# A change to a kernel

A Trainium2 kernel in Tile for eight cores. Each change is traced through the code before it is run; then its result is given, and at the end why.

## The reference

~~~python
import numpy as np
import jax
import jax.numpy as jnp
def _softmax(x, axis=-1):
    return jax.nn.softmax(x, axis=axis)
def _gelu(x):
    return jax.nn.gelu(x, approximate=True)
def _silu(x):
    return jax.nn.silu(x)
def _sigmoid(x):
    return jax.nn.sigmoid(x)
def _layernorm(x, axis=-1, eps=1e-5):
    m = jnp.mean(x, axis=axis, keepdims=True)
    v = jnp.var(x, axis=axis, keepdims=True)
    return (x - m) / jnp.sqrt(v + eps)
def _scatter_add(tgt, idx, src, axis=0):
    return tgt.at[idx].add(src)
def _segment_sum(src, seg, n):
    return jax.ops.segment_sum(src, seg, n)
kernel_name = 'mk_adj_resnorm_d2_adj_512_d5411a'
def setup_float32(seed: int = 0):
    np.random.seed(seed)
    _w = jnp.asarray
    def _rec_inputs():
        import jax
        import jax.numpy as jnp
        _gk = jax.random.key(0)
        x = -0.0002928 + 1 * jax.random.normal(jax.random.fold_in(_gk, 1), (4096, 512), jnp.float32)
        _a = jax.random.bernoulli(jax.random.fold_in(_gk, 2), 0.00390625, (4096, 4096))
        _a = jnp.logical_or(_a, jnp.swapaxes(_a, -1, -2))
        _a = jnp.logical_or(_a, jnp.eye(4096, dtype=bool))
        _af = _a.astype(jnp.float32)
        _af = _af * jax.random.uniform(jax.random.fold_in(_gk, 3), (4096, 4096), jnp.float32, 0.05, 5.41998)
        adj = _af
        return x, adj
    x, adj = _rec_inputs()
    def _L0_gnn_setup():
        import jax, jax.numpy as jnp
        import numpy as np
        N = 8192
        D = 512
        key = jax.random.key(0)
        ks = jax.random.split(key, 6)
        s = 1.0 / np.sqrt(D)
        return {'x': jax.random.normal(ks[0], (N, D), jnp.float32), 'spatial_encoding': jax.random.normal(ks[1], (N, N), jnp.float32), 'edge_encoding': jax.random.normal(ks[2], (N, N), jnp.float32), 'Wq': jax.random.normal(ks[3], (D, D), jnp.float32) * s, 'bq': jnp.zeros((D,), jnp.float32), 'Wk': jax.random.normal(ks[4], (D, D), jnp.float32) * s, 'bk': jnp.zeros((D,), jnp.float32), 'Wv': jax.random.normal(ks[5], (D, D), jnp.float32) * s, 'bv': jnp.zeros((D,), jnp.float32)}
    _L0_gnn_all = _L0_gnn_setup()
    _L0_gnn_in = {k: v for k, v in _L0_gnn_all.items() if k in ('Wq', 'bq', 'Wk', 'bk', 'Wv', 'bv', )}
    del _L0_gnn_all
    def _L1_gnn_setup():
        import jax, jax.numpy as jnp
        import numpy as np
        N, NFEAT, NHID = (10000, 512, 128)
        key = jax.random.key(0)
        k_x, k_adj, k_w1, k_b1, k_w2, k_b2 = jax.random.split(key, 6)
        x = jax.random.normal(k_x, (N, NFEAT), dtype=jnp.float32)
        adj = jax.random.uniform(k_adj, (N, N), dtype=jnp.float32)
        s1 = 1.0 / np.sqrt(NHID)
        s2 = 1.0 / np.sqrt(NFEAT)
        W1 = jax.random.uniform(k_w1, (NFEAT, NHID), minval=-s1, maxval=s1, dtype=jnp.float32)
        b1 = jax.random.uniform(k_b1, (NHID,), minval=-s1, maxval=s1, dtype=jnp.float32)
        W2 = jax.random.uniform(k_w2, (NHID, NFEAT), minval=-s2, maxval=s2, dtype=jnp.float32)
        b2 = jax.random.uniform(k_b2, (NFEAT,), minval=-s2, maxval=s2, dtype=jnp.float32)
        return {'x': x, 'adj': adj, 'W1': W1, 'b1': b1, 'W2': W2, 'b2': b2}
    _L1_gnn_all = _L1_gnn_setup()
    _L1_gnn_in = {k: v for k, v in _L1_gnn_all.items() if k in ('W1', 'b1', 'W2', 'b2', )}
    del _L1_gnn_all
    return {
        "x": x,
        "adj": adj,
        "L0_gnn_Wq": _L0_gnn_in["Wq"],
        "L0_gnn_bq": _L0_gnn_in["bq"],
        "L0_gnn_Wk": _L0_gnn_in["Wk"],
        "L0_gnn_bk": _L0_gnn_in["bk"],
        "L0_gnn_Wv": _L0_gnn_in["Wv"],
        "L0_gnn_bv": _L0_gnn_in["bv"],
        "L1_gnn_W1": _L1_gnn_in["W1"],
        "L1_gnn_b1": _L1_gnn_in["b1"],
        "L1_gnn_W2": _L1_gnn_in["W2"],
        "L1_gnn_b2": _L1_gnn_in["b2"],
    }
def reference_float32(x, adj, L0_gnn_Wq, L0_gnn_bq, L0_gnn_Wk, L0_gnn_bk, L0_gnn_Wv, L0_gnn_bv, L1_gnn_W1, L1_gnn_b1, L1_gnn_W2, L1_gnn_b2):
    import jax
    import jax.numpy as jnp
    def _L0_gnn_ref(x, spatial_encoding, edge_encoding, Wq, bq, Wk, bk, Wv, bv):
        import jax, jax.numpy as jnp
        import numpy as np
        N = 8192
        D = 512
        q = x @ Wq.T + bq
        k = x @ Wk.T + bk
        v = x @ Wv.T + bv
        scale = 1.0 / jnp.sqrt(jnp.asarray(q.shape[-1], q.dtype))
        a = q @ k.T * scale + spatial_encoding + edge_encoding
        attn = jax.nn.softmax(a, axis=-1)
        return attn @ v
    def _L1_gnn_ref(x, adj, W1, b1, W2, b2):
        import jax, jax.numpy as jnp
        import numpy as np
        N, NFEAT, NHID = (10000, 512, 128)
        h = jax.nn.relu(adj @ (x @ W1) + b1)
        out = adj @ (h @ W2) + b2
        return out
    x = _layernorm(x + _L0_gnn_ref(x, adj, adj, L0_gnn_Wq, L0_gnn_bq, L0_gnn_Wk, L0_gnn_bk, L0_gnn_Wv, L0_gnn_bv), axis=-1)
    x = _layernorm(x + _L1_gnn_ref(x, adj, L1_gnn_W1, L1_gnn_b1, L1_gnn_W2, L1_gnn_b2), axis=-1)
    return x
_drawn_inputs = setup_float32
def setup_float32(seed=0):
    import zlib
    import numpy as np
    out = dict(_drawn_inputs(seed))
    spreads = {'L0_gnn_bq': (0.0, 0.396), 'L0_gnn_bk': (0.0, 2.0), 'L0_gnn_bv': (0.0, 0.1)}
    factors = {'L1_gnn_b1': 23.096, 'L1_gnn_b2': 64.0}
    for name, (base, spread) in spreads.items():
        noise = np.random.default_rng([zlib.crc32(name.encode()), seed]).standard_normal(out[name].shape)
        drawn = base * np.exp(spread * noise) if base else spread * noise
        out[name] = jnp.asarray(drawn.astype(out[name].dtype))
    for name, factor in factors.items():
        out[name] = (out[name] * factor).astype(out[name].dtype)
    return out
def setup_inputs():
    return {k: jnp.asarray(v).astype(jnp.bfloat16) for k, v in setup_float32(0).items()}
def reference(**inputs):
    out = reference_float32(**{k: v.astype(jnp.float32) for k, v in inputs.items()})
    return jax.tree.map(lambda v: v.astype(jnp.bfloat16), out)
~~~

## The kernel

This version passes the check below.

~~~python
from concourse import mybir
import concourse.bass as bass
from concourse.masks import make_identity
from concourse.dve_ops import TENSOR_ADD_SAT
from concourse.libnrt import PhysicalAddress, get_dma_mask_from_physical, logical_to_physical_core_id
BF = mybir.dt.bfloat16
F32 = mybir.dt.float32
I32 = mybir.dt.int32
ALU = mybir.AluOpType
AF = mybir.ActivationFunctionType
ENG = mybir.EngineType
CORES = ("core_a", "core_b", "hbm")
GROUPS = [list(range(8))]
EPS = 1e-5
HALF_SCALE = 0.5 / 512 ** 0.5
LAG = 10
NM = 32 - LAG
WARM = 5
NS = 30
CLAMP = 35.0
SUM_LO, SUM_HI = 1e-20, 1e30
PARTIES = [(0, (1, 2)), (0, (4, 5, 6)), (1, (0,)), (0, (3, 7)),
           (1, (1, 2)), (1, (4, 5, 6)), (1, (3, 7)),
           (2, (0, 1, 2)), (2, (4, 5, 6)), (2, (3, 7)),
           (3, (0, 1, 2)), (3, (4, 5, 6)), (3, (3, 7))]
def party(v, rank):
    k = [u == v and rank in ranks for u, ranks in PARTIES if ranks != (0,)].index(True)
    return k if k < 4 else 4 + k
def input_shard_spec():
    return {"adj": (CORES, None), "L0_gnn_Wk": (None, ("core_b", "hbm")), "L0_gnn_Wq": (None, "core_a")}
def kernel(tc, ins, outs):
    nc = tc.nc
    x, adj = ins["x"], ins["adj"]
    out = outs[0]
    with tc.sbuf_pool(name="keep", bufs=1) as keep, tc.psum_pool(name="ps", bufs=8) as ps:
        def bank(shape, dt, name):
            return ps.tile(shape, dt, name=name, tag="bank")
        stage_cm = tc.sbuf_pool(name="stage", bufs=1)
        stage = stage_cm.__enter__()
        wq = keep.tile([128, 4, 256], BF, name="wq", tag="a")
        wk = stage.tile([128, 4, 128], BF, name="wk")
        xo = stage.tile([128, 4, 512], BF, name="xo")
        xs = stage.tile([128, 512], BF, name="xs")
        xq = stage.tile([128, 3, 4, 128], BF, name="xq")
        bq = stage.tile([128, 4], BF, name="bq")
        pid = nc.scalar.partition_id()
        def x_tiles(p):
            half = nc.s_assert_within(p >> 2, 0, 1)
            quarter = nc.s_assert_within(p & 3, 0, 3)
            v = x[:, :].rearrange("(s q p u) d -> q u p s d", s=4, q=2, u=4)
            return v[bass.ds(half, 1), bass.ds(quarter, 1)].rearrange("q u p s d -> p (q u s) d")
        def load_xo(eng, p, h):
            eng.dma_start(out=xo[:, :, 256 * h:256 * h + 256],
                          in_=x[bass.ds(p * 512, 512), 256 * h:256 * h + 256].rearrange("(p v) d -> p v d", v=4))
        load_xo(nc.scalar, pid, 0)
        nc.scalar.dma_start(out=xs[:], in_=x_tiles(pid)[:, 0, :])
        load_xo(nc.scalar, pid, 1)
        eps = keep.tile([128, 1], F32, name="eps")
        nc.vector.memset(eps[:], EPS)
        e0 = stage.tile([128, 1], F32, name="e0")
        nc.scalar.activation(e0[:], eps[:], AF.Exp)
        nc.sync.dma_start(out=wk[:], in_=ins["L0_gnn_Wk"][:, :].rearrange("(p k) d -> p k d", k=4))
        for k in (0, 2):
            nc.sync.dma_start(out=wq[:, k:k + 2, :], in_=ins["L0_gnn_Wq"][:, :].rearrange("(p k) d -> p k d", k=4)[:, k:k + 2, :])
        nc.sync.dma_start(out=bq[:], in_=ins["L0_gnn_bq"][:].rearrange("(p k) -> p k", k=4))
        pid_sp = nc.sync.partition_id()
        ident = keep.tile([128, 128], BF, name="ident")
        make_identity(nc, ident[:])
        ones = keep.tile([128, 128], BF, name="ones")
        nc.gpsimd.memset(ones[:], 1.0)
        warm = stage.tile([128, 512], BF, name="warm", tag="bv_r")
        nc.vector.memset(warm[:], 0.0)
        warm_ps = bank([128, 512], F32, "warm_ps")
        for _ in range(WARM):
            nc.tensor.matmul(warm_ps[:], lhsT=warm[:, 0:128], rhs=warm[:], start=True, stop=True)
        XT = keep.tile([128, 32, 512], BF, name="XT", tag="xt")
        xn = keep.tile([128, 32, 512], BF, name="xn")
        adjT = keep.tile([128, 32, 512], BF, name="adjT")
        PT = keep.tile([128, 32, 512], BF, name="PT")
        acc = keep.tile([128, 2, 512], F32, name="acc")
        for h in range(2):
            nc.gpsimd.memset(acc[:, h, :], 0.0)
        qT = keep.tile([128, 4, 512], BF, name="qT")
        xoT = stage.tile([128, 4, 512], BF, name="xoT", tag="c")
        wvt = keep.tile([128, 4, 512], BF, name="wvt")
        w1 = keep.tile([128, 4, 128], BF, name="w1")
        w2 = stage.tile([128, 512], BF, name="w2")
        w2c = keep.tile([128, 512], BF, name="w2c")
        b1b = keep.tile([128, 128], BF, name="b1b")
        b2b = stage.tile([128, 512], BF, name="b2b")
        b2c = keep.tile([128, 512], BF, name="b2c")
        xb = keep.tile([128, 4, 512], F32, name="xb")
        sums = keep.tile([128, 4], F32, name="sums")
        rcp = keep.tile([128, 4], F32, name="rcp")
        ob = [keep.tile([128, 4, 128], BF, name=f"ob{v}") for v in range(4)]
        def load_quads(name, src, c0, as_=None):
            if as_ is None:
                as_ = stage.tile([128, 16, 128], BF, name=name, tag="as", bufs=3)
            for a in range(4):
                c1 = c0 + 128 * a
                nc.sync.dma_start(out=as_[32 * a:32 * a + 32],
                                  in_=src[:, c1:c1 + 128].rearrange("(b c) f -> c b f", c=32))
            return as_
        def load_adj(r, as_=None):
            return load_quads(f"as{r}", adj, 512 * r, as_)
        def xcols(t, d):
            return xn[:, t, :].rearrange("p (q u) -> p u q", u=4)[:, d, :]
        def load_xn(r, lo=0, hi=4):
            nc.sync.dma_start(out=xn[:, 4 * r + lo:4 * r + hi, :],
                              in_=x[512 * r:512 * r + 512, :].rearrange("(p v) d -> p v d", v=4)[:, lo:hi, :])
        def spread(dst, u, as_):
            nc.vector.transpose(out=dst.rearrange("p (b c) -> p b c", c=32),
                                in_=as_[:].rearrange("p b (q u) -> p b u q", u=4)[:, :, u, :])
        def center(src, dst, name):
            st = stage.tile([128, 6], F32, name=f"st_{name}")
            mv = stage.tile([128, 2], F32, name=f"mv_{name}")
            nc.vector.bn_stats(out=st[:], in_=src[:])
            nc.vector.bn_aggr(out=mv[:], in_=st[:])
            nc.vector.tensor_scalar(out=dst[:], in0=src[:], scalar1=mv[:, 0:1], scalar2=0.0, op0=ALU.subtract, op1=ALU.add)
        sends = {}
        def transpose_tile(s, tp=None):
            xm = stage.tile([128, 512], BF, name=f"xm{s}", tag="xm", bufs=2)
            if s == 0:
                for m in range(4):
                    nc.tensor.transpose(tp[:, m, :], xs[:].rearrange("p (q m) -> p m q", m=4)[:, m, :], ident[:])
                nc.scalar.copy(xm[:], tp[:].rearrange("p m q -> p (m q)"))
            else:
                nc.vector.transpose(out=xm[:].rearrange("p (u b c) -> p u b c", u=4, c=32),
                                    in_=xq[:, s - 1].rearrange("p b (q u) -> p u b q", u=4))
            sends[s] = xm
        def send_tile(cc, s):
            inc = cc.remote_dma_broadcast_einops(XT[:, 8 * s:8 * s + 8, :], sends[s][:], remote_sem=cc.sems[s],
                                                 repeat="R p f -> S p R f")
            cc.wait_inc(cc.sems[s], inc, acquire=[XT[:, 8 * s:8 * s + 8, :]])
        def scores(t, name, sp=None, ms=range(4)):
            if sp is None:
                sp = bank([128, 512], F32, name)
            for m in ms:
                nc.tensor.matmul(sp[:], lhsT=XT[:, t, 128 * m:128 * m + 128], rhs=qT[:, m, :], start=(m == 0), stop=(m == 3))
            return sp
        def row_sums(tag, src):
            sm = bank([128, 4], F32, f"sum_ps{tag}")
            for v in range(4):
                nc.tensor.matmul(sm[:, v:v + 1], lhsT=src.rearrange("p (q v) -> p v q", v=4)[:, v, :], rhs=ones[:, 0:1],
                                 start=True, stop=True)
            return sm
        ORDER = {ENG.PE, ENG.DVE, ENG.Activation, ENG.SP, ENG.Pool}
        ms_all = stage.tile([128, 2, 8, 128], BF, name="ms", tag="b")
        ms = [ms_all[:, h] for h in range(2)]
        mu = stage.tile([128, 8, 32], BF, name="mu")
        with tc.collective(replica_groups=GROUPS, sems=7, shared_outs=[XT[:], ms_all[:], mu[:]]) as cc, tc.manual_schedule(engines=ORDER):
            table = stage.tile([128, 32], BF, name="table")
            nc.vector.reduce_max(table[:], ident[:].rearrange("p (j u) -> p j u", u=4), axis=mybir.AxisListType.X)
            pick = stage.tile([128, 4], BF, name="pick")
            nc.vector.reduce_max(pick[:], ident[:].rearrange("p (j u) -> p u j", u=4), axis=mybir.AxisListType.X)
            mine = [stage.tile([128, 128], BF, name=f"mine{h}") for h in range(2)]
            mine_u = stage.tile([128, 32], BF, name="mine_u")
            mp = [bank([128, 128], F32, f"mp{h}") for h in range(2)]
            for k in range(4):
                for h in range(2):
                    nc.tensor.matmul(mp[h][:], lhsT=wq[:, k, 128 * h:128 * h + 128], rhs=wk[:, k, :],
                                     start=(k == 0), stop=(k == 3))
            nc.tensor.matmul(warm_ps[:], lhsT=warm[:, 0:128], rhs=warm[:], start=True, stop=True)
            up = bank([128, 1], F32, "up")
            for k in range(4):
                nc.tensor.matmul(up[:], lhsT=wk[:, k, :], rhs=bq[:, k:k + 1], start=(k == 0), stop=(k == 3))
            def evac(on_act, dst, src):
                if on_act:
                    nc.scalar.copy(dst, src)
                else:
                    nc.vector.tensor_copy(dst, src)
            for h in range(2):
                evac(False, mine[h][:], mp[h][:])
            uc = stage.tile([128, 1], F32, name="uc")
            nc.vector.tensor_copy(uc[:], up[:])
            nc.vector.tensor_scalar(out=mine_u[:], in0=table[:], scalar1=uc[:], scalar2=0.0, op0=ALU.mult, op1=ALU.add)
            for h in range(2):
                inc = cc.remote_dma_broadcast_einops(ms[h], mine[h][:], remote_sem=cc.sems[5 + h], repeat="R p f -> S p R f")
                cc.wait_inc(cc.sems[5 + h], inc, acquire=[ms[h]])
            inc = cc.remote_dma_broadcast_einops(mu[:], mine_u[:], remote_sem=cc.sems[4], repeat="R p f -> S p R f")
            cc.wait_inc(cc.sems[4], inc, acquire=[mu[:]])
            def xo_tile(d):
                tp = bank([128, 4, 128], BF, f"xot_ps{d}")
                for v in range(4):
                    nc.tensor.transpose(tp[:, v, :], xo[:, v, 128 * d:128 * d + 128], ident[:])
                evac(d % 2 == 0, xoT[:, d, :].rearrange("p (q v) -> p v q", v=4), tp[:])
            xo_tile(0)
            transpose_tile(0, bank([128, 4, 128], BF, "xt_ps0"))
            send_tile(cc, 0)
            as0 = stage.tile([128, 16, 128], BF, name="as0", tag="as", bufs=3)
            nc.gpsimd.tensor_copy(as0[:, 0, 0:1], sends[0][:, 0:1])
            staged = {0: load_adj(0, as0)}
            xt = x_tiles(pid_sp)
            def load_xq(s):
                for a in range(4):
                    nc.sync.dma_start(out=xq[32 * a:32 * a + 32, s - 1],
                                      in_=xt[:, s, 128 * a:128 * a + 128].rearrange("(b c) f -> c b f", c=32))
            load_xq(1)
            load_xn(0, 0, 2)
            staged[1] = load_adj(1)
            load_xn(0, 2, 4)
            u_sb = keep.tile([128, 4], F32, name="u_sb")
            for d in range(1, 4):
                xo_tile(d)
            qps = [bank([128, 512], F32, f"qp{m}") for m in range(4)]
            def qmm(m, d):
                nc.tensor.matmul(qps[m][:], lhsT=ms[d % 2][:, 4 * (d // 2):4 * (d // 2) + 4, :].rearrange("p c (j m) -> p m (c j)", m=4)[:, m], rhs=xoT[:, d, :],
                                 start=(d == 0), stop=(d == 3))
            for d in (0, 2):
                for m in range(4):
                    qmm(m, d)
            u_ps = bank([128, 4], F32, "u_ps")
            nc.tensor.matmul(u_ps[:], lhsT=mu[:, 0:4, :].rearrange("p c j -> p (c j)"), rhs=pick[:], start=True, stop=True)
            nc.vector.tensor_scalar(out=u_sb[:], in0=u_ps[:], scalar1=HALF_SCALE, scalar2=0.0, op0=ALU.mult, op1=ALU.add)
            for m in range(4):
                qmm(m, 1)
                qmm(m, 3)
                if m % 2:
                    nc.scalar.activation(qT[:, m, :], qps[m][:], AF.Identity, bias=u_sb[:, m:m + 1], scale=HALF_SCALE)
                else:
                    nc.vector.tensor_scalar(out=qT[:, m, :], in0=qps[m][:], scalar1=HALF_SCALE, scalar2=u_sb[:, m:m + 1],
                                            op0=ALU.mult, op1=ALU.add)
            OT = None
            done = 0
            for t in range(32):
                r, u = divmod(t, 4)
                if t == 0:
                    spread(adjT[:, 0, :], 0, staged[0])
                    spread(adjT[:, 1, :], 1, staged[0])
                    bvb = stage.tile([128, 512], BF, name="bvb", tag="bv_r")
                if u == 0:
                    if r:
                        load_xn(r)
                    if r in (1, 3):
                        load_xq(2 + r // 2)
                    if 0 < r < 6:
                        staged[r + 2] = load_adj(r + 2)
                    if r == 3:
                        nc.sync.dma_start(out=bvb[:], in_=ins["L0_gnn_bv"][:].partition_broadcast(128))
                        nc.sync.dma_start(out=b2b[:], in_=ins["L1_gnn_b2"][:].partition_broadcast(128))
                        nc.sync.dma_start(out=b1b[:], in_=ins["L1_gnn_b1"][:].partition_broadcast(128))
                    if r == 6:
                        wv = load_quads("wv", ins["L0_gnn_Wv"], 0)
                    if r == 4:
                        nc.sync.dma_start(out=w1[:], in_=ins["L1_gnn_W1"][:, :].rearrange("(k p) d -> p k d", p=128))
                        nc.sync.dma_start(out=w2[:], in_=ins["L1_gnn_W2"][:, :])
                if t == 0:
                    first = [scores(e, f"s{e}", None, range(3)) for e in range(2)]
                    for e in range(2):
                        scores(e, None, first[e], (3,))
                sp = first[t] if t < 2 else scores(t, f"s{t}")
                if u % 2 == 0:
                    T = stage.tile([128, 2, 512], F32, name=f"T{t}", tag="T", bufs=2)
                nc.vector.custom_op(TENSOR_ADD_SAT, out=T[:, u % 2, :], in0=sp[:], in1=adjT[:, t, :], s0=CLAMP, s1=-3e38)
                if t == 1:
                    spread(adjT[:, 2, :], 2, staged[0])
                if t in (1, 9, 17):
                    transpose_tile(1 + t // 8)
                    send_tile(cc, 1 + t // 8)
                    if t == 1:
                        as2 = stage.tile([128, 16, 128], BF, name="as2", tag="as", bufs=3)
                        nc.gpsimd.tensor_copy(as2[:, 0, 0:1], sends[1][:, 0:1])
                        staged[2] = load_adj(2, as2)
                for t2 in () if t < 2 else (3,) if t == 2 else (4, 5) if t == 3 else () if t == 6 else (8, 9) if t == 7 else (t + 2,) if t < 30 else ():
                    spread(adjT[:, t2, :], t2 % 4, staged[t2 // 4])
                for u2 in {27: (0,), 28: (1,), 31: (2, 3)}.get(t, ()):
                    spread(wvt[:, u2, :], u2, wv)
                if t >= 30:
                    nc.scalar.activation(PT[:, t, :], T[:, u % 2, :], AF.Exp, scale=2.0)
                elif u % 2:
                    nc.scalar.activation(PT[:, t - 1:t + 1, :], T[:], AF.Exp, scale=2.0)
                    if t == NS - 1:
                        acb = stage.tile([128, 2, 512], BF, name="acb", tag="b")
                    if t < NS:
                        nc.gpsimd.tensor_tensor(out=acb[:] if t == NS - 1 else acc[:], in0=acc[:],
                                                in1=PT[:, t - 1:t + 1, :], op=ALU.add)
                if t == 18:
                    for v in range(4):
                        nc.gpsimd.tensor_tensor(out=xb[:, v, :], in0=xo[:, v, :], in1=bvb[:], op=ALU.add)
                if t in (20, 22):
                    center(*((w2, w2c, "w2") if t == 20 else (b2b, b2c, "b2")))
                if OT is None and t >= 6:
                    OT = [bank([128, 512], F32, f"OT{d}") for d in range(4)]
                if t >= 6:
                    target = min(NM, (2, 4, 4, 4)[t - 6] if t < 10 else 5 + (t - 10) * (NM - 5) // 19)
                    while done < target:
                        for d in range(4):
                            nc.tensor.matmul(OT[d][:], lhsT=xcols(done, d), rhs=PT[:, done, :],
                                             start=(done == 0), stop=(done == NM - 1))
                        done += 1
                if done == NM and t == 29:
                    ots = keep.tile([128, 4, 512], F32, name="ots", tag="a")
                    for d in range(3):
                        evac(d % 2 == 0, ots[:, d, :], OT[d][:])
                if t == 30:
                    evac(False, ots[:, 3, :], OT[3][:])
            assert done == NM, done
        def lag_bank(v):
            return bank([128, 4, 128], F32, f"lag{v}")
        def late_av(lp, v, d_range=range(4), t_range=range(NM, 32)):
            for d in d_range:
                for t in t_range:
                    nc.tensor.matmul(lp[:, d, :], lhsT=xcols(t, d),
                                     rhs=PT[:, t, :].rearrange("p (q v) -> p v q", v=4)[:, v, :],
                                     start=(t == NM), stop=(t == 31))
        def join(v, lp):
            nc.vector.tensor_tensor(out=ob[v][:], in0=lp[:], in1=ots[:].rearrange("p d (q v) -> p d v q", v=4)[:, :, v, :],
                                    op=ALU.add)
        with tc.manual_schedule(engines={ENG.PE}):
            lps = [lag_bank(v) for v in range(4)]
            for ts in (range(NM, 30), range(30, 32)):
                for v in range(4):
                    late_av(lps[v], v, (0,), ts)
            late_av(lps[0], 0, (1, 2))
            total = [stage.tile([128, 512], BF, name=f"total{k}", tag="xm", bufs=2) for k in range(2)]
            nc.vector.tensor_tensor(out=total[0][:], in0=acb[:, 0, :], in1=acb[:, 1, :], op=ALU.add)
            nc.vector.tensor_tensor(out=total[1][:], in0=PT[:, 30, :], in1=PT[:, 31, :], op=ALU.add)
            nc.vector.tensor_tensor(out=total[0][:], in0=total[0][:], in1=total[1][:], op=ALU.add)
            sm = row_sums("a", total[0][:])
            nc.vector.tensor_copy(sums[:], sm[:])
            ok = keep.tile([128, 4], BF, name="ok")
            ok2 = keep.tile([128, 4], BF, name="ok2")
            nc.vector.tensor_scalar(out=ok[:], in0=sums[:], scalar1=SUM_LO, scalar2=1.0, op0=ALU.is_ge, op1=ALU.mult)
            nc.vector.scalar_tensor_tensor(out=ok2[:], in0=sums[:], scalar=SUM_HI, in1=ok[:], op0=ALU.is_le, op1=ALU.mult)
            late_av(lps[0], 0, (3,))
            late_av(lps[1], 1, (1,), range(NM, 26))
            join(0, lps[0])
            okp = bank([1, 1], F32, "ok_ps")
            for v in range(4):
                nc.tensor.matmul(okp[:], lhsT=ok2[:, v:v + 1], rhs=ones[:, 0:1], start=(v == 0), stop=(v == 3))
            flag = keep.tile([1, 1], I32, name="flag")
            nc.vector.tensor_scalar(out=flag[:], in0=okp[:], scalar1=511.5, scalar2=1.0, op0=ALU.is_lt, op1=ALU.mult)
            late_av(lps[1], 1, (1,), range(26, 32))
            late_av(lps[1], 1, (2, 3))
        bad = nc.values_load(flag[0:1, 0:1], engines=[ENG.PE, ENG.DVE, ENG.Activation, ENG.Pool, ENG.SP], min_val=0, max_val=1)
        with tc.If(bad > 0):
            rm = stage.tile([128, 2, 512], F32, name="rm", tag="T", bufs=2)
            R, mB = rm[:, 0, :], rm[:, 1, :]
            tmp2 = stage.tile([128, 2, 512], F32, name="tmp", tag="T", bufs=2)
            tmp, identf, mk = tmp2[:, 0, :], tmp2[:, 1, 0:128], tmp2[:, 1, 128:129]
            dg = stage.tile([128, 128], BF, name="dg", tag="bv_r")
            def at(tile, t):
                return tile[:, bass.ds(t, 1), :].rearrange("p o q -> p (o q)")
            def shifted(t, name):
                sp = bank([128, 512], F32, name)
                for m in range(4):
                    nc.tensor.matmul(sp[:], lhsT=at(XT, t)[:, 128 * m:128 * m + 128], rhs=qT[:, m, :],
                                     start=(m == 0), stop=(m == 3))
                nc.vector.tensor_tensor(out=tmp, in0=sp[:], in1=at(adjT, t), op=ALU.add)
            nc.vector.tensor_copy(identf, ident[:])
            nc.vector.memset(R, -3e38)
            with tc.For_i(0, 32, 1) as t:
                shifted(t, "f")
                nc.vector.tensor_tensor(out=R, in0=R, in1=tmp, op=ALU.max)
            with tc.For_i(0, 512, 128) as k:
                rp = bank([128, 128], F32, "rp")
                nc.vector.tensor_copy(tmp[:, 0:128], R[:, bass.ds(k, 128)])
                nc.tensor.transpose(rp[:], tmp[:, 0:128], identf)
                nc.vector.reduce_max(mk, rp[:], axis=mybir.AxisListType.X)
                nc.vector.tensor_scalar(out=dg[:], in0=ident[:], scalar1=mk, scalar2=0.0, op0=ALU.mult, op1=ALU.add)
                bpk = bank([128, 128], F32, "bpk")
                nc.tensor.matmul(bpk[:], lhsT=ones[:], rhs=dg[:], start=True, stop=True)
                nc.vector.tensor_copy(mB[:, bass.ds(k, 128)], bpk[:])
            nc.gpsimd.memset(acc[:], 0.0)
            nc.vector.memset(ots[:], 0.0)
            with tc.For_i(0, 32, 1) as t:
                shifted(t, "g")
                nc.vector.tensor_tensor(out=tmp, in0=tmp, in1=mB, op=ALU.subtract)
                nc.scalar.activation(at(PT, t), tmp, AF.Exp, scale=2.0)
                nc.gpsimd.tensor_tensor(out=acc[:, 0, :], in0=acc[:, 0, :], in1=at(PT, t), op=ALU.add)
                for d in range(4):
                    fo = bank([128, 512], F32, f"fo{d}")
                    nc.tensor.matmul(fo[:], lhsT=at(xn, t).rearrange("p (q u) -> p u q", u=4)[:, d, :], rhs=at(PT, t), start=True, stop=True)
                    nc.vector.tensor_tensor(out=ots[:, d, :], in0=ots[:, d, :], in1=fo[:], op=ALU.add)
            nc.vector.tensor_copy(acb[:, 0, :], acc[:, 0, :])
            sm2 = row_sums("b", acb[:, 0, :])
            nc.vector.tensor_copy(sums[:], sm2[:])
            nc.vector.tensor_copy(ob[0][:], ots[:].rearrange("p d (q v) -> p d v q", v=4)[:, :, 0, :])
            for v in range(1, 4):
                nc.vector.memset(lps[v][:], 0.0)
            nc.gpsimd.memset(PT[:, NM:32, :], 0.0)
        nc.vector.reciprocal(rcp[:], sums[:])
        join(1, lps[1])
        stage_cm.__exit__(None, None, None)
        with tc.sbuf_pool(name="late", bufs=1) as late:
            Y = [late.tile([128, 8, 128], BF, name=f"Y{v}") for v in range(4)]
            H = [late.tile([128, 8, 128], BF, name=f"H{v}") for v in range(4)]
            fin_all = keep.tile([128, 4, 8, 512], BF, name="fin", tag="xt")
            fin = [fin_all[:, v] for v in range(4)]
            x1b = [late.tile([128, 512], BF, name=f"x1b{v}") for v in range(4)]
            def stats(z, name, n=2):
                st = late.tile([128, 6], F32, name=f"st{name}", tag="st", bufs=2)
                mv = late.tile([128, 2], F32, name=f"mv{name}", tag=f"mv{name[0]}", bufs=n)
                rstd = late.tile([128, 1], F32, name=f"rs{name}", tag=f"rs{name[0]}", bufs=n)
                nc.vector.bn_stats(out=st[:], in_=z[:])
                nc.vector.bn_aggr(out=mv[:], in_=st[:])
                nc.scalar.activation(rstd[:], mv[:, 1:2], AF.Abs_reciprocal_sqrt, bias=eps[:])
                return mv, rstd
            def project(v):
                wp = bank([128, 512], F32, f"wp{v}")
                for d in range(4):
                    nc.tensor.matmul(wp[:], lhsT=ob[v][:, d, :], rhs=wvt[:, d, :], start=(d == 0), stop=(d == 3))
                return wp
            with tc.collective(replica_groups=GROUPS, sems=16,
                               shared_outs=[t[:] for t in Y + H] + [fin_all[:]]) as cc:
                x1 = [None] * 4
                x1T = [None] * 4
                z, mvs, rstds = [None] * 4, [None] * 4, [None] * 4
                def first_z(v, wp):
                    z[v] = late.tile([128, 512], F32, name=f"z{v}")
                    nc.vector.scalar_tensor_tensor(out=z[v][:], in0=wp[:], scalar=rcp[:, v:v + 1], in1=xb[:, v, :],
                                                   op0=ALU.mult, op1=ALU.add)
                def first_stats(v):
                    mvs[v], rstds[v] = stats(z[v], f"a{v}", 4)
                def first_norm(v):
                    x1[v] = late.tile([128, 512], BF, name=f"x1_{v}", tag="x1", bufs=2)
                    nc.vector.tensor_scalar(out=x1[v][:], in0=z[v][:], scalar1=mvs[v][:, 0:1], scalar2=rstds[v][:],
                                            op0=ALU.subtract, op1=ALU.mult)
                def add_b2(v):
                    nc.vector.tensor_scalar(out=z[v][:], in0=z[v][:], scalar1=mvs[v][:, 0:1], scalar2=rstds[v][:],
                                            op0=ALU.subtract, op1=ALU.mult)
                    nc.vector.tensor_tensor(out=x1b[v][:], in0=z[v][:], in1=b2c[:], op=ALU.add)
                def turn(v, n=1):
                    w = 4 // n
                    tps = [bank([128, w, 128], BF, f"x1t_ps{v}{h}") for h in range(n)]
                    for k in range(4):
                        nc.tensor.transpose(tps[k // w][:, k % w, :], x1[v][:, 128 * k:128 * k + 128], ident[:])
                    x1T[v] = late.tile([128, 4, 128], BF, name=f"x1T{v}", tag="x1T", bufs=2)
                    for h in range(n):
                        evac(h == 0, x1T[v][:, w * h:w * h + w, :], tps[h][:])
                def send_y(v):
                    yp = bank([128, 128], F32, f"yp{v}")
                    for k in range(4):
                        nc.tensor.matmul(yp[:], lhsT=x1T[v][:, k, :], rhs=w1[:, k, :], start=(k == 0), stop=(k == 3))
                    yb = late.tile([128, 128], BF, name=f"yb{v}")
                    nc.scalar.copy(yb[:], yp[:])
                    inc = cc.remote_dma_broadcast_einops(Y[v][:], yb[:], remote_sem=cc.sems[v], repeat="R p f -> S p R f")
                    cc.wait_inc(cc.sems[v], inc, acquire=[Y[v][:]])
                order = tc.manual_schedule(engines={ENG.PE, ENG.DVE, ENG.Activation})
                order.__enter__()
                first_z(0, project(0))
                first_stats(0)
                late_av(lps[2], 2, (1, 2, 3))
                first_norm(0)
                join(2, lps[2])
                wp1 = project(1)
                turn(0)
                first_z(1, wp1)
                late_av(lps[3], 3, (1, 2))
                send_y(0)
                first_stats(1)
                first_norm(1)
                late_av(lps[3], 3, (3,))
                join(3, lps[3])
                wp2 = project(2)
                turn(1)
                wp3 = project(3)
                send_y(1)
                first_z(2, wp2)
                first_stats(2)
                first_z(3, wp3)
                first_norm(2)
                adjv = adjT[:].rearrange("p t (q v) -> p t v q", v=4)
                hp = [bank([128, 128], F32, f"hp{v}") for v in range(4)]
                def pass1(u, v):
                    for r in range(8):
                        nc.tensor.matmul(hp[v][:], lhsT=adjv[:, 4 * r + u, v, :], rhs=Y[u][:, r, :],
                                         start=(u == 0 and r == 0), stop=(u == 3 and r == 7))
                    if u == 3:
                        hb = late.tile([128, 128], BF, name=f"hb{v}")
                        nc.vector.custom_op(TENSOR_ADD_SAT, out=hb[:], in0=hp[v][:], in1=b1b[:], s0=3e38, s1=0.0)
                        return cc.remote_dma_broadcast_einops(H[v][:], hb[:], remote_sem=cc.sems[4 + v],
                                                              repeat="R p f -> S p R f")
                for v in range(3):
                    pass1(0, v)
                first_stats(3)
                turn(2, 2)
                first_norm(3)
                pass1(0, 3)
                pass1(1, 0)
                send_y(2)
                turn(3)
                pass1(1, 1)
                pass1(1, 2)
                send_y(3)
                pass1(1, 3)
                for v in range(3):
                    pass1(2, v)
                add_b2(0)
                add_b2(1)
                for v in range(3):
                    pass1(3, v)
                pass1(2, 3)
                inc = pass1(3, 3)
                add_b2(2)
                add_b2(3)
                for v in range(4):
                    cc.wait_inc(cc.sems[4 + v], inc, acquire=[H[v][:]])
                order.__exit__(None, None, None)
                order = tc.manual_schedule(engines={ENG.PE})
                order.__enter__()
                outv = out[:, :].rearrange("(r p v) d -> v p r d", p=128, v=4)
                res = [fin[v][:, 0, :] for v in range(4)]
                op, gp, gb = [None] * 4, [None] * 4, [None] * 4
                def residual(v):
                    op[v] = [bank([128, 256], F32, f"op{v}{h}") for h in range(2)]
                    for h in range(2):
                        nc.tensor.matmul(op[v][h][:], lhsT=ident[:], rhs=x1b[v][:, 256 * h:256 * h + 256], start=True, stop=False)
                def pass2(u, v, rs=range(8)):
                    if u == 0 and rs[0] == 0:
                        gp[v] = bank([128, 128], F32, f"gp{v}")
                    for r in rs:
                        nc.tensor.matmul(gp[v][:], lhsT=H[u][:, r, :], rhs=adjv[:, 4 * r + u, v, :],
                                         start=(u == 0 and r == 0), stop=(u == 3 and r == 7))
                    if u == 3:
                        gb[v] = late.tile([128, 128], BF, name=f"gb{v}", tag="gb", bufs=2)
                        nc.scalar.copy(gb[v][:], gp[v][:])
                def project2(v):
                    for h in range(2):
                        nc.tensor.matmul(op[v][h][:], lhsT=gb[v][:], rhs=w2c[:, 256 * h:256 * h + 256], start=False, stop=True)
                def finish(v):
                    ss = late.tile([128, 2], F32, name=f"ss{v}", tag="ss", bufs=2)
                    part = late.tile([128, 1], F32, name=f"part{v}", tag="part", bufs=2)
                    rstd = late.tile([128, 1], F32, name=f"rsb{v}", tag="rsb", bufs=2)
                    for h in range(2):
                        sq = late.tile([128, 256], BF, name=f"sq{v}{h}", tag="sq", bufs=2)
                        nc.scalar.activation(sq[:], op[v][h][:], AF.Square, accum_out=ss[:, h:h + 1])
                        if h == 0:
                            nc.vector.tensor_scalar(out=part[:], in0=ss[:, 0:1], scalar1=1 / 512, scalar2=EPS,
                                                    op0=ALU.mult, op1=ALU.add)
                    nc.scalar.activation(rstd[:], ss[:, 1:2], AF.Abs_reciprocal_sqrt, bias=part[:], scale=1 / 512)
                    nc.vector.tensor_scalar(out=res[v][:, 0:256], in0=op[v][0][:], scalar1=rstd[:], scalar2=0.0,
                                            op0=ALU.mult, op1=ALU.add)
                    nc.scalar.activation(res[v][:, 256:512], op[v][1][:], AF.Identity, scale=rstd[:])
                    for arm in tc.SwitchCoreId([ENG.Pool, ENG.Activation, ENG.SP], n=128):
                        rank = arm.logical % 8
                        if rank == 0:
                            if v == 0:
                                nc.scalar.dma_start(out=outv[v][:, 0, :], in_=res[v])
                            continue
                        root = int(logical_to_physical_core_id(arm.logical - rank))
                        pa = PhysicalAddress.from_phys(root)
                        cc.remote_dma(fin[v][:, rank, :], res[v], remote_sem=cc.sems[party(v, rank)], pid=pa.pnc,
                                      routing_id=pa.rid,
                                      dma_engine_mask=get_dma_mask_from_physical(int(arm.pa.phys), root))
                for u, v, rs in ((0, 0, range(8)), (0, 1, range(4)), (1, 0, range(8)), (0, 1, range(4, 8)),
                                 (2, 0, range(8)), (3, 0, range(8))):
                    pass2(u, v, rs)
                for v in range(4):
                    residual(v)
                    if v == 0:
                        pass2(1, 1, range(4))
                    elif v < 3:
                        pass2(0, v + 1, range(4))
                    project2(v)
                    finish(v)
                    if v < 3:
                        for u in range(4):
                            if v or u:
                                pass2(u, v + 1, range(4 if u == (0 if v else 1) else 0, 8))
                order.__exit__(None, None, None)
                order = tc.manual_schedule(engines={ENG.SP})
                order.__enter__()
                for arm in tc.SwitchCoreId([ENG.Pool, ENG.SP], n=128):
                    if arm.logical % 8:
                        continue
                    base = arm.logical
                    root = int(arm.pa.phys)
                    n = {k: bin(get_dma_mask_from_physical(int(logical_to_physical_core_id(base + k)), root)).count("1")
                         for k in range(1, 8)}
                    for v, ranks in PARTIES:
                        a, b = ranks[0], ranks[-1] + 1
                        step = ranks[1] - a if len(ranks) > 1 else 1
                        if ranks != (0,):
                            cc.wait_inc(cc.sems[party(v, a)], sum(n[k] for k in ranks if k),
                                        acquire=[fin[v][:, max(a, 1):b:step, :]])
                        nc.sync.dma_start(out=outv[v][:, a:b:step, :], in_=fin[v][:, a:b:step, :])
                order.__exit__(None, None, None)
~~~

## The check

Each version is built for the chip and then run in the instruction-level simulator with its race detector on. The run must end, and the outputs must be finite and agree with the reference within bounds. A version can fail by a data race, a semaphore race, a deadlock, NaN or inf, wrong values, a read of memory that it has not written, or a refusal by the build. The simulator fills memory that was never written with NaN and refuses most reads of bytes that still belong to an earlier tile. Tile gives a tile its slot at its first write; tiles of one tag take their slots in the order in which the code first writes them, while other ready work may be reordered; a deadlock over slots is found when the kernel is built.

## Change 1, to the kernel above

~~~diff
--- before.py
+++ after.py
@@ -45,10 +45,8 @@
         bq = stage.tile([128, 4], BF, name="bq")
         pid = nc.scalar.partition_id()
         def x_tiles(p):
-            half = nc.s_assert_within(p >> 2, 0, 1)
-            quarter = nc.s_assert_within(p & 3, 0, 3)
-            v = x[:, :].rearrange("(s q p u) d -> q u p s d", s=4, q=2, u=4)
-            return v[bass.ds(half, 1), bass.ds(quarter, 1)].rearrange("q u p s d -> p (q u s) d")
+            v = x[:, :].rearrange("(s p u) d -> u p s d", s=4, u=8)
+            return v[bass.ds(p, 1)].rearrange("u p s d -> p (u s) d")
         def load_xo(eng, p, h):
             eng.dma_start(out=xo[:, :, 256 * h:256 * h + 256],
                           in_=x[bass.ds(p * 512, 512), 256 * h:256 * h + 256].rearrange("(p v) d -> p v d", v=4))
@@ -81,7 +79,8 @@
         for h in range(2):
             nc.gpsimd.memset(acc[:, h, :], 0.0)
         qT = keep.tile([128, 4, 512], BF, name="qT")
-        xoT = stage.tile([128, 4, 512], BF, name="xoT", tag="c")
+        xoT_as = stage.tile([128, 16, 256], BF, name="xoT_as", tag="as", bufs=2)
+        xoT = xoT_as[:, 0:8, :].rearrange("p (d h) f -> p d (h f)", d=4)
         wvt = keep.tile([128, 4, 512], BF, name="wvt")
         w1 = keep.tile([128, 4, 128], BF, name="w1")
         w2 = stage.tile([128, 512], BF, name="w2")
@@ -93,24 +92,25 @@
         sums = keep.tile([128, 4], F32, name="sums")
         rcp = keep.tile([128, 4], F32, name="rcp")
         ob = [keep.tile([128, 4, 128], BF, name=f"ob{v}") for v in range(4)]
-        def load_quads(name, src, c0, as_=None):
+        def load_quads(name, src, c0, n, as_=None):
             if as_ is None:
-                as_ = stage.tile([128, 16, 128], BF, name=name, tag="as", bufs=3)
+                as_ = stage.tile([128, 16, 256], BF, name=name, tag="as", bufs=2)
             for a in range(4):
-                c1 = c0 + 128 * a
-                nc.sync.dma_start(out=as_[32 * a:32 * a + 32],
-                                  in_=src[:, c1:c1 + 128].rearrange("(b c) f -> c b f", c=32))
+                c1 = c0 + 32 * n * a
+                nc.sync.dma_start(out=as_[32 * a:32 * a + 32, :, 0:32 * n],
+                                  in_=src[:, c1:c1 + 32 * n].rearrange("(b c) f -> c b f", c=32))
             return as_
-        def load_adj(r, as_=None):
-            return load_quads(f"as{r}", adj, 512 * r, as_)
+        def load_adj(R, as_=None):
+            return load_quads(f"as{R}", adj, 1024 * R, 8, as_)
         def xcols(t, d):
             return xn[:, t, :].rearrange("p (q u) -> p u q", u=4)[:, d, :]
         def load_xn(r, lo=0, hi=4):
+            R, o = r // 2, 4 * (r % 2)
             nc.sync.dma_start(out=xn[:, 4 * r + lo:4 * r + hi, :],
-                              in_=x[512 * r:512 * r + 512, :].rearrange("(p v) d -> p v d", v=4)[:, lo:hi, :])
-        def spread(dst, u, as_):
+                              in_=x[1024 * R:1024 * R + 1024, :].rearrange("(p v) d -> p v d", v=8)[:, o + lo:o + hi, :])
+        def spread(dst, u, as_, n=8):
             nc.vector.transpose(out=dst.rearrange("p (b c) -> p b c", c=32),
-                                in_=as_[:].rearrange("p b (q u) -> p b u q", u=4)[:, :, u, :])
+                                in_=as_[:, :, 0:32 * n].rearrange("p b (q u) -> p b u q", u=n)[:, :, u, :])
         def center(src, dst, name):
             st = stage.tile([128, 6], F32, name=f"st_{name}")
             mv = stage.tile([128, 2], F32, name=f"mv_{name}")
@@ -187,7 +187,7 @@
             xo_tile(0)
             transpose_tile(0, bank([128, 4, 128], BF, "xt_ps0"))
             send_tile(cc, 0)
-            as0 = stage.tile([128, 16, 128], BF, name="as0", tag="as", bufs=3)
+            as0 = stage.tile([128, 16, 256], BF, name="as0", tag="as", bufs=2)
             nc.gpsimd.tensor_copy(as0[:, 0, 0:1], sends[0][:, 0:1])
             staged = {0: load_adj(0, as0)}
             xt = x_tiles(pid_sp)
@@ -197,8 +197,8 @@
                                       in_=xt[:, s, 128 * a:128 * a + 128].rearrange("(b c) f -> c b f", c=32))
             load_xq(1)
             load_xn(0, 0, 2)
-            staged[1] = load_adj(1)
             load_xn(0, 2, 4)
+            load_xn(1)
             u_sb = keep.tile([128, 4], F32, name="u_sb")
             for d in range(1, 4):
                 xo_tile(d)
@@ -229,18 +229,18 @@
                     spread(adjT[:, 1, :], 1, staged[0])
                     bvb = stage.tile([128, 512], BF, name="bvb", tag="bv_r")
                 if u == 0:
-                    if r:
+                    if r > 1:
                         load_xn(r)
                     if r in (1, 3):
                         load_xq(2 + r // 2)
-                    if 0 < r < 6:
-                        staged[r + 2] = load_adj(r + 2)
+                    if r in (2, 4):
+                        staged[1 + r // 2] = load_adj(1 + r // 2)
                     if r == 3:
                         nc.sync.dma_start(out=bvb[:], in_=ins["L0_gnn_bv"][:].partition_broadcast(128))
                         nc.sync.dma_start(out=b2b[:], in_=ins["L1_gnn_b2"][:].partition_broadcast(128))
                         nc.sync.dma_start(out=b1b[:], in_=ins["L1_gnn_b1"][:].partition_broadcast(128))
                     if r == 6:
-                        wv = load_quads("wv", ins["L0_gnn_Wv"], 0)
+                        wv = load_quads("wv", ins["L0_gnn_Wv"], 0, 4)
                     if r == 4:
                         nc.sync.dma_start(out=w1[:], in_=ins["L1_gnn_W1"][:, :].rearrange("(k p) d -> p k d", p=128))
                         nc.sync.dma_start(out=w2[:], in_=ins["L1_gnn_W2"][:, :])
@@ -258,13 +258,13 @@
                     transpose_tile(1 + t // 8)
                     send_tile(cc, 1 + t // 8)
                     if t == 1:
-                        as2 = stage.tile([128, 16, 128], BF, name="as2", tag="as", bufs=3)
-                        nc.gpsimd.tensor_copy(as2[:, 0, 0:1], sends[1][:, 0:1])
-                        staged[2] = load_adj(2, as2)
+                        as1 = stage.tile([128, 16, 256], BF, name="as1", tag="as", bufs=2)
+                        nc.gpsimd.tensor_copy(as1[:, 0, 0:1], sends[1][:, 0:1])
+                        staged[1] = load_adj(1, as1)
                 for t2 in () if t < 2 else (3,) if t == 2 else (4, 5) if t == 3 else () if t == 6 else (8, 9) if t == 7 else (t + 2,) if t < 30 else ():
-                    spread(adjT[:, t2, :], t2 % 4, staged[t2 // 4])
+                    spread(adjT[:, t2, :], t2 % 8, staged[t2 // 8])
                 for u2 in {27: (0,), 28: (1,), 31: (2, 3)}.get(t, ()):
-                    spread(wvt[:, u2, :], u2, wv)
+                    spread(wvt[:, u2, :], u2, wv, 4)
                 if t >= 30:
                     nc.scalar.activation(PT[:, t, :], T[:, u % 2, :], AF.Exp, scale=2.0)
                 elif u % 2:
~~~

### Trace

1. Hunks in order.
- `x_tiles`: the row set behind each core's `xs` and `xq` changes from `(s q p u)` with q=2, u=4 to `(s p u)` with u=8.
- `xoT`: moves from tag `c` to a view of a tile in tag `as`, which now has bufs=2 and slots of 16x256 bf16.
- `load_quads`, `load_adj`, `load_xn`, `spread`: 1024-key groups with n=8; `wv` keeps n=4.
- `as0` is reshaped; `load_adj(1)` leaves the prologue and `load_xn(1)` joins it.
- Main loop: `load_xn` for r>1, `load_adj` at r=2 and r=4, `as1` at t=1, `spread` indices `t2 % 8` and `t2 // 8`.
- No hunk touches `load_xo`, `pass1`, `pass2` or `adjv`.

2. Space. Before, `as` took 3 x 16 x 128 x 2 = 12288 bytes per partition and `xoT` 4096, which makes 16384. Now 2 x 16 x 256 x 2 = 16384. Growth is zero.

3. The view. `xoT_as[:, 0:8, :].rearrange("p (d h) f -> p d (h f)", d=4)` gives [128, 4, 512], with h and f contiguous (2 x 256). `xo_tile(d)` writes all 512 columns of `xoT[:, d, :]` before `qmm(m, d)` reads them. The bytes from block 8 on are never read under that tile.

4. Do two `as` slots jam? First writes in order: `xoT_as` (by `xo_tile(0)`), `as0` (Pool copy), `as1` (t=1), R=2 (t=8), R=3 (t=16), `wv` (t=24).
- `as1` takes the slot of `xoT_as`, whose last readers are the `qmm` calls with d=3, before the t=0 scores. Those need `xo` from the scalar queue, and `ms`; neither depends on a later SP load.
- R=2 takes the slot of `as0`. Its last reader is tile 7, spread at t=5, ahead of t=8.
- R=3 takes `as1`, last read as tile 15 at t=13, ahead of t=16.
- `wv` takes R=2, last read as tile 23 at t=21, ahead of t=24.
Each reuse waits only on instructions earlier in the ordered queues, so no cycle exists.

5. Is each adjacency tile loaded before its spread? Tile 8 is spread at t=7, with `as1` loaded at t=1. Tile 16 is spread at t=14, loaded at t=8. Tile 24 is spread at t=22, loaded at t=16. For `wv`, the DMA fills `as_[..., 0:128]` and `spread(..., 4)` reads `as_[:, :, 0:32 * n]`, the same 128 columns. `xn` tiles 0 to 7 are loaded in the prologue and 8 to 11 at t=8; `done` is at most 4 through t=9. No unwritten byte is read here.

6. Operand legality. The new `spread` input steps 8 bf16 elements within a partition, with 16 blocks of 32; partitions come from dim 0. The Trainium skill page on SBUF requires element-aligned starts and partitions from dim 0 only, and both hold. In `x_tiles`, `bass.ds(p, 1)` on a dim of 8 is in bounds for p = 0..7, the range that `p * 512` with length 512 in `load_xo` also needs on 4096 rows.

7. First layer, key order. Core p sends, for block s, rows 1024s + 8*partition + p, which land in `XT[:, 8s+p, :]` because the broadcast places source R at slot R. So tile t = 8R+u holds keys 1024R + 8p + u.
- `adjT`: partition 32a+q receives column 1024R + 256a + 8q + u, which is 1024R + 8(32a+q) + u. Equal.
- `xn`: for r=3, R=1 and o=4, so tiles 12..15 hold rows 1024 + 8p + 4..7. Equal.
Scores, exponentials and the value product therefore agree in key order. Softmax sums do not depend on order, so `ob` and `x1` come out right.

8. Who else reads `adjT`? `pass1` does: `lhsT=adjv[:, 4 * r + u, v, :], rhs=Y[u][:, r, :]`. The matmul contracts over partitions, so tile 4r+u of `adjT` must hold the keys whose rows are in `Y[u][:, r, :]`.

9. Rows in `Y`. `x1[v]` comes from query order: `xo` is `x[bass.ds(p * 512, 512), ...].rearrange("(p v) d -> p v d", v=4)`, and `ob[v]` picks queries 4q+v. So core r's `yb` for index u holds global rows 512r + 4p + u, and the broadcast puts it at slot r of `Y[u]`.

10. Comparison with the new tiles. Old tile 4r+u: keys 512r + 4p + u, equal to the rows of `Y`. New tile 4r+u: keys 1024(r//2) + 8p + 4(r%2) + u.
- r=0, u=0, p=1: `Y` row 4, `adjT` key 8.
- r=1, u=0, p=0: `Y` row 512, `adjT` key 4.
- r=7, u=3, p=127: 4095 on both sides; the ends coincide, the interior does not.
Could the sum over r and u repair it? It covers every key once and every row once, but pairs them wrongly, so the product is with a permuted `Y`.

11. `pass2` has the same fault: `H[u][:, r, :]` carries rows 512r + 4p + u from core r, against the same `adjv[:, 4 * r + u, v, :]`. No line between reorders `Y`, `H` or `adjT`.

12. Is the error within bounds? Each row of `adj` has roughly 32 nonzeros with values up to about 5.4, and the wrong pairing replaces the neighbours by unrelated rows. The second layer's term is large beside `x1` before the last normalisation, so the output differs broadly. It stays finite: `relu`, sums and a reciprocal square root of a positive variance.

13. Weighing. Slots, bytes, operand shapes, loads and the first layer close. The fault in steps 10 and 11 is certain on every schedule and raises no error. The forecast is finite but wrong output from the second layer.

Verdict before the run: it gives wrong values (chance of passing: 3 in 100).

### Result

The version gave wrong values.

~~~text
AssertionError: relative error 3.599258e-01 > 2e-2
assert 0.3599257673205522 < 0.02
~~~

## Trying a fix

Step 10's pairing explains the relative error 3.599258e-01 > 2e-2, and step 11 repeats it. One core's `Y` tile needs 128 adjacency columns from its 512 per quad, so tile 4r+u must return to rows 512r + 4p + u; reordering only reads cannot mend mixed-core tiles.

~~~diff
--- before.py
+++ after.py
@@ -46,6 +46,8 @@
         pid = nc.scalar.partition_id()
         def x_tiles(p):
-            v = x[:, :].rearrange("(s p u) d -> u p s d", s=4, u=8)
-            return v[bass.ds(p, 1)].rearrange("u p s d -> p (u s) d")
+            half = nc.s_assert_within(p >> 2, 0, 1)
+            quarter = nc.s_assert_within(p & 3, 0, 3)
+            v = x[:, :].rearrange("(s q p u) d -> q u p s d", s=4, q=2, u=4)
+            return v[bass.ds(half, 1), bass.ds(quarter, 1)].rearrange("q u p s d -> p (q u s) d")
         def load_xo(eng, p, h):
             eng.dma_start(out=xo[:, :, 256 * h:256 * h + 256],
@@ -97,7 +99,8 @@
                 as_ = stage.tile([128, 16, 256], BF, name=name, tag="as", bufs=2)
             for a in range(4):
-                c1 = c0 + 32 * n * a
-                nc.sync.dma_start(out=as_[32 * a:32 * a + 32, :, 0:32 * n],
-                                  in_=src[:, c1:c1 + 32 * n].rearrange("(b c) f -> c b f", c=32))
+                for h in range(n // 4):
+                    c1 = c0 + 512 * h + 128 * a
+                    nc.sync.dma_start(out=as_[32 * a:32 * a + 32, :, 128 * h:128 * h + 128],
+                                      in_=src[:, c1:c1 + 128].rearrange("(b c) f -> c b f", c=32))
             return as_
         def load_adj(R, as_=None):
@@ -106,10 +109,10 @@
             return xn[:, t, :].rearrange("p (q u) -> p u q", u=4)[:, d, :]
         def load_xn(r, lo=0, hi=4):
-            R, o = r // 2, 4 * (r % 2)
             nc.sync.dma_start(out=xn[:, 4 * r + lo:4 * r + hi, :],
-                              in_=x[1024 * R:1024 * R + 1024, :].rearrange("(p v) d -> p v d", v=8)[:, o + lo:o + hi, :])
-        def spread(dst, u, as_, n=8):
+                              in_=x[512 * r:512 * r + 512, :].rearrange("(p v) d -> p v d", v=4)[:, lo:hi, :])
+        def spread(dst, u, as_):
+            h = u // 4
             nc.vector.transpose(out=dst.rearrange("p (b c) -> p b c", c=32),
-                                in_=as_[:, :, 0:32 * n].rearrange("p b (q u) -> p b u q", u=n)[:, :, u, :])
+                                in_=as_[:, :, 128 * h:128 * h + 128].rearrange("p b (q u) -> p b u q", u=4)[:, :, u % 4, :])
         def center(src, dst, name):
             st = stage.tile([128, 6], F32, name=f"st_{name}")
@@ -265,5 +268,5 @@
                     spread(adjT[:, t2, :], t2 % 8, staged[t2 // 8])
                 for u2 in {27: (0,), 28: (1,), 31: (2, 3)}.get(t, ()):
-                    spread(wvt[:, u2, :], u2, wv, 4)
+                    spread(wvt[:, u2, :], u2, wv)
                 if t >= 30:
                     nc.scalar.activation(PT[:, t, :], T[:, u % 2, :], AF.Exp, scale=2.0)
~~~

Tile 8R+4h+u now holds keys 1024R + 512h + 4p + u in `XT`, `adjT` and `xn`, which are the rows of `Y` and `H`. The 1024-key slots, `xoT` sharing and load points remain. Each group takes eight DMAs of 128-column runs instead of four of 256, so the longer runs are given up. Space is unchanged and every spread column is loaded. A race brought in by the changed loads is the remaining risk. Chance of passing: 91 in 100.

The patched version passed the check.

The run confirms that restoring the shared key order cures the fault; the patched version was not run on a chip. It keeps two slots, 1024-column staging and `xoT` sharing, but gives up the 256-column runs and the u=8 order. The words "from its 512 per quad" are loose: one tile needs 128 of its core's 512 adjacency columns, 32 from each of the four 128-column loads. "must return" is too strong: moving `Y` and `H` rows into the `adjT` order is another place, untried.

## Why change 1 failed

The rule comes from the code: `pass1` sums over partitions, so tile 4r+u of `adjT` must hold, partition for partition, the keys whose rows sit in `Y[u][:, r, :]`; `pass2` asks the same of `H[u][:, r, :]`. Before the change, the `adj` loads by `512 * r` and the `u=4` order in `spread` matched the row order that `load_xo` gives `Y` and `H`; `x_tiles` and `load_xn` kept the first layer in that same key order. A chip would compute the same wrong product, since this is plain indexing (not run).

The trace in hindsight. The forecast was right, by the right cause: steps 8 to 11 decided it by comparing the key order of `adjT` with the row order of `Y` and `H`.

One detail of step 10 is false: "the ends coincide, the interior does not". At r=2, u=0, p=0 both sides are 1024. They agree at p=0 for even r and at p=127 for odd r, which is 32 of 4096 keys. The pairing is still wrong for the rest, so the finding stands.

The result settles step 12: the error exceeds the bound, though its size cannot be derived from the page.

To carry over. When a change regroups the keys held by a tile that two stages contract over, write the key number as a formula in tile and partition for every operand paired with it, including later stages whose lines the diff leaves alone.
